# A change to a kernel

A Trainium2 kernel in Tile for eight cores. Each change is traced through the code before it is run; then its result is given, and at the end why.

## The inputs

From the reference program:

~~~python
kernel_name = 'mk_adj_preln_d1_adj_r2_1e0d8c'
_drawn_inputs = setup_float32
def setup_float32(seed: int=0):
    np.random.seed(seed)
    _w = jnp.asarray
    def _rec_inputs():
        import jax
        import jax.numpy as jnp
        _gk = jax.random.key(0)
        x = -0.0005207 + 1.001 * jax.random.normal(jax.random.fold_in(_gk, 1), (3327, 256), jnp.float32)
        _a = jax.random.bernoulli(jax.random.fold_in(_gk, 2), 0.00961827, (3327, 3327))
        _a = jnp.logical_or(_a, jnp.eye(3327, dtype=bool))
        _af = _a.astype(jnp.float32)
        _af = _af * jax.random.uniform(jax.random.fold_in(_gk, 3), (3327, 3327), jnp.float32, 0.05, 1)
        adj = _af
        return (x, adj)
    x, adj = _rec_inputs()
    def _L0_gnn_setup():
        import jax, jax.numpy as jnp
        import numpy as np
        N, D_IN, D_ATTN, STEPS, P_NUC, TAU = (2048, 256, 64, 2, 0.9, 1.0)
        LN_EPS = 1e-05
        def _xavier(key, shape):
            fan_in, fan_out = (shape[-2], shape[-1])
            lim = np.sqrt(6.0 / (fan_in + fan_out))
            return jax.random.uniform(key, shape, jnp.float32, -lim, lim)
        def _adj_from_feats(Xa, W1, W2, W3):
            Q = Xa @ W1
            K = Xa @ W3
            logits = Q @ W2 @ K.T / TAU
            idx = jnp.argsort(-logits, axis=1)
            vals = jnp.take_along_axis(logits, idx, axis=1)
            csum = jnp.cumsum(jax.nn.softmax(vals, axis=1), axis=1)
            k_i = jnp.sum(csum < P_NUC, axis=1) + 1
            ranks = jnp.arange(logits.shape[1])[None, :]
            keep_sorted = ranks < k_i[:, None]
            inv = jnp.argsort(idx, axis=1)
            keep = jnp.take_along_axis(keep_sorted, inv, axis=1)
            masked = jnp.where(keep, logits, -jnp.inf)
            return jax.nn.softmax(masked, axis=1)
        key = jax.random.key(0)
        ks = jax.random.split(key, 9)
        return {'X': jax.random.normal(ks[0], (N, D_IN), jnp.float32), 'S': jax.random.uniform(ks[1], (N, N), jnp.float32), 'W1': _xavier(ks[2], (D_IN, D_ATTN)), 'W2': _xavier(ks[3], (D_ATTN, D_ATTN)), 'W3': _xavier(ks[4], (D_IN, D_ATTN)), 'U1': _xavier(ks[5], (STEPS, D_IN, D_IN)), 'U2': _xavier(ks[6], (STEPS, D_IN, D_IN)), 'U3': _xavier(ks[7], (STEPS, D_IN, D_IN)), 'gamma': jnp.ones((D_IN,), jnp.float32), 'beta': jnp.zeros((D_IN,), jnp.float32)}
    _L0_gnn_all = _L0_gnn_setup()
    _L0_gnn_in = {k: v for k, v in _L0_gnn_all.items() if k in ('W1', 'W2', 'W3', 'U1', 'U2', 'U3', 'gamma', 'beta')}
    del _L0_gnn_all
    return {'x': x, 'adj': adj, 'L0_gnn_W1': _L0_gnn_in['W1'], 'L0_gnn_W2': _L0_gnn_in['W2'], 'L0_gnn_W3': _L0_gnn_in['W3'], 'L0_gnn_U1': _L0_gnn_in['U1'], 'L0_gnn_U2': _L0_gnn_in['U2'], 'L0_gnn_U3': _L0_gnn_in['U3'], 'L0_gnn_gamma': _L0_gnn_in['gamma'], 'L0_gnn_beta': _L0_gnn_in['beta']}
def setup_float32(seed=0):
    import zlib
    import numpy as np
    out = dict(_drawn_inputs(seed))
    spreads = {'L0_gnn_gamma': (1.0, 0.2), 'L0_gnn_beta': (0.0, 0.1)}
    factors = {}
    for name, (base, spread) in spreads.items():
        noise = np.random.default_rng([zlib.crc32(name.encode()), seed]).standard_normal(out[name].shape)
        drawn = base * np.exp(spread * noise) if base else spread * noise
        out[name] = jnp.asarray(drawn.astype(out[name].dtype))
    for name, factor in factors.items():
        out[name] = (out[name] * factor).astype(out[name].dtype)
    return out
def setup_inputs():
    return {k: jnp.asarray(v).astype(jnp.bfloat16) for k, v in setup_float32(0).items()}
~~~

## The kernel

This version passes the check below. Lines that stand in the diff are not repeated here, as marked.

~~~python
import numpy as np
import concourse.bass as bass
from concourse import mybir
from concourse.masks import make_identity
A = mybir.AluOpType
F = mybir.ActivationFunctionType
AX = mybir.AxisListType
BF = mybir.dt.bfloat16
F16 = mybir.dt.float16
F32 = mybir.dt.float32
U32 = mybir.dt.uint32
N = 3327
NP = 3328
OWN = 416
QW = 832
D = 256
DA = 64
EPS = 1e-5
PN = 0.9
# ... lines 20 to 25 stand in the diff
def input_shard_spec():
    return {}
def kernel(tc, ins, outs):
    nc = tc.nc
    out = outs[0]
    x, adj = ins["x"], ins["adj"]
    W1, W2, W3 = ins["L0_gnn_W1"], ins["L0_gnn_W2"], ins["L0_gnn_W3"]
    U1, U2, U3 = ins["L0_gnn_U1"], ins["L0_gnn_U2"], ins["L0_gnn_U3"]
    gam, bet = ins["L0_gnn_gamma"], ins["L0_gnn_beta"]
    V, S, G, PE = nc.vector, nc.scalar, nc.gpsimd, nc.tensor
    flag_np = np.ones((8, 32), np.float32)
    flag_np[7, 31] = 0.0
    flags = nc.inline_tensor(flag_np, name="rowflags")
    gm_np = (np.arange(128)[:, None] % 32 == np.arange(128)[None, :] % 32).astype(np.float32)
    gmat = nc.inline_tensor(gm_np, name="gmat")
    pid = nc.sync.partition_id()
    row0 = pid * OWN
    last = nc.s_assert_le(pid * OWN + (OWN - 1) - (pid // 7), N - 1)
    with tc.sbuf_pool(name="c", bufs=1) as cp, \
         tc.sbuf_pool(name="big", bufs=1) as bp, \
         tc.sbuf_pool(name="wt", bufs=2) as wp, \
         tc.sbuf_pool(name="w", bufs=3) as sp, \
         tc.psum_pool(name="psl", bufs=2) as pl, \
         tc.psum_pool(name="pss", bufs=2) as ps, \
         tc.psum_pool(name="psa", bufs=2) as pa:
        xo = cp.tile([128, 4, D], BF, name="xo")
        nc.sync.dma_start(out=xo[:, 0:3, :], in_=x[bass.ds(row0, 384), :].rearrange("(t p) f -> p t f", p=128))
# ... lines 53 to 63 stand in the diff
        V.memset(So[:, :, N:NP], 0.0)
        for t in range(3):
# ... lines 66 to 77 stand in the diff
        gm = cp.tile([128, 128], F32, name="gm")
        nc.scalar.dma_start(out=gm[:], in_=gmat[:, :])
        idb = cp.tile([128, 128], BF, name="idb")
        idf = cp.tile([128, 128], F32, name="idf")
        make_identity(nc, idf[:])
        V.tensor_copy(idb[:], idf[:])
        onesb = cp.tile([128, 1], BF, name="onesb")
# ... lines 85 to 91 stand in the diff
            st = sp.tile([128, 6], F32, name="lnst")
            mv = sp.tile([128, 2], F32, name="lnmv")
            rs = sp.tile([128, 2], F32, name="lnrs")
            V.bn_stats(st[:n], src)
            V.bn_aggr(mv[:n], st[:n])
# ... lines 97 to 106 stand in the diff
                for t, (o, n) in enumerate(QT):
                    PE.transpose(p[:, o:o + n], src(t, n)[:, 128 * k:128 * (k + 1)], idb[:n, :n])
                V.tensor_copy(dst[:, k, :], p[:])
# ... lines 110 to 119 stand in the diff
            pq = ps.tile([DA, OWN], F32, name="pq", tag="s")
            for k in range(2):
# ... lines 122 to 130 stand in the diff
            main, tail = shared
            inc = cc.remote_dma_broadcast_einops(main[:], src[:, 0:3, :], remote_sem=sems[0], repeat="R p t f -> S p R t f")
            cc.remote_dma_broadcast_einops(tail[:], src[0:32, 3, :], remote_sem=sems[1], repeat="R p f -> S p R f")
        def merge_tail(tail, dst):
            for g in range(4):
                eng = nc.sync
                eng.dma_start(out=dst[32 * g:32 * g + 32, :, :], in_=tail[:].rearrange("p (h g) f -> p g h f", g=4)[:, g, :, :])
        def blocks(main, tail):
# ... lines 139 to 145 stand in the diff
        with tc.collective(replica_groups=GROUPS, shared_outs=[KT0[:], HG[:], HGs[:]], sems=3) as cc:
            s = cc.sems
            cc.remote_dma_broadcast_einops(KT0[:], kT[:], remote_sem=s[0], repeat="R p f -> S p R f")
            gather_rows(snd, D, "h", (HG, HGs), s[1:], cc)
            cc.wait_inc(s[0], 16, acquire=[KT0[:]])
            cc.wait_inc(s[1], 16, acquire=[HG[:]])
            cc.wait_inc(s[2], 16, acquire=[HGs[:]])
        merge_tail(HGs, HGt)
        q2T0 = proj_q(hT, "0")
        E = bp.tile([128, 3, NP], F16, name="E")
        ED = bp.tile([128, QW], F16, name="ED")
        V.memset(E[:, :, N:NP], 0.0)
        V.memset(ED[96:128, QW - 1:QW], 0.0)
        def attention(q2T, KTg, sfx):
            KTf = KTg[:].rearrange("p r f -> p (r f)")
# ... lines 161 to 215 stand in the diff
            S.activation(ED[:, 0:QW - 1], p[:, 0:QW - 1], F.Exp, bias=nmx[:, 3:4], accum_out=td[:, 0:1])
            S.activation(ED[0:96, QW - 1:QW], p[0:96, QW - 1:QW], F.Exp, bias=nmx[0:96, 3:4], accum_out=td[0:96, 1:2])
# ... lines 218 to 293 stand in the diff
                        nb = min(8, NB - c)
                        p = ps.tile([128, 8, 128], BF, name="ptw", tag="s")
# ... lines 296 to 302 stand in the diff
                else:
                    p = ps.tile([128, 8, 128], BF, name="ptw", tag="s")
                    for j in range(6):
                        PE.transpose(p[:, j, :], Wv[:, j // 3, 128 * (j % 3):128 * (j % 3) + 128], idb[:])
                    p2 = ps.tile([128, 2, 32], F32, name="ptwd", tag="s")
                    for r in range(8):
                        q = 32 * (r % 4)
                        PE.matmul(p2[q:q + 32, r // 4, :], Wv[:, r % 2, 384:416],
                                  idb[:, 32 * (r // 2):32 * (r // 2) + 32], start=True, stop=True, tile_position=(0, q))
# ... lines 312 to 415 stand in the diff
                p = ps.tile([128, D], F32, name="pv3", tag="s")
# ... lines 417 to 423 stand in the diff
            with tc.collective(replica_groups=GROUPS, shared_outs=[KT1[:], V3G[:], V3Gs[:]], sems=3) as cc:
                s = cc.sems
                cc.remote_dma_broadcast_einops(KT1[:], kT1[:], remote_sem=s[0], repeat="R p f -> S p R f")
                gather_rows(v3, D, "v3", (V3G, V3Gs), s[1:], cc)
                cc.wait_inc(s[0], 16, acquire=[KT1[:]])
                cc.wait_inc(s[1], 16, acquire=[V3G[:]])
                cc.wait_inc(s[2], 16, acquire=[V3Gs[:]])
            merge_tail(V3Gs, V3Gt)
            q2T1 = proj_q(aT, "1")
            for qt, (o, n) in enumerate(QT):
                p = ps.tile([128, D], F32, name="pya", tag="s")
# ... lines 435 to 451 stand in the diff
            cc.wait_inc(s[0], 16, acquire=[FG[:]])
            cc.wait_inc(s[1], 16, acquire=[FGs[:]])
        for r in range(8):
            eng = nc.sync if r % 2 else nc.scalar
            eng.dma_start(out=out[r * OWN:r * OWN + 384, :].rearrange("(t p) f -> p t f", p=128), in_=FG[:, r, :, :])
        nc.sync.dma_start(out=out[0:7 * OWN, :].rearrange("(r c) f -> c r f", c=OWN)[384:416, :, :], in_=FGs[:, 0:7, :])
        nc.scalar.dma_start(out=out[7 * OWN + 384:N, :], in_=FGs[0:31, 7, :])
~~~

## The check

Each version is built for the chip and then run in the instruction-level simulator with its race detector on. The run must end, and the outputs must be finite and agree with the reference within bounds. A version can fail by a data race, a semaphore race, a deadlock, NaN or inf, wrong values, a read of memory that it has not written, or a refusal by the build. The simulator fills memory that was never written with NaN and refuses most reads of bytes that still belong to an earlier tile. Tile gives a tile its slot at its first write; tiles of one tag take their slots in the order in which the code first writes them, while other ready work may be reordered; a deadlock over slots is found when the kernel is built. The race detector takes semaphore waits and drains, with what follows from them, as order. Queue order serves between TensorE's matmuls and transposes, except in the row-tile case below; on another engine it does not order a compute instruction's write after an earlier compute instruction's read, whatever the distance. It also counts as data races, when nothing orders them, two engines on one PSUM bank and 32-partition quadrant, reads included; two matmuls from different row tiles of one tiling mode into one bank and quadrant; and two Pool instructions in which different Q7 cores both read or both write the same 16 partitions, the cores being counted from each operand's start partition. A wait on an engine's compute instruction covers its earlier compute instructions. Most reads of SBUF or PSUM bytes last written under another tensor's name are refused, padding included.

## Change 1, to the kernel above

~~~diff
--- before.py
+++ after.py
@@ -20,6 +20,8 @@
 ROUNDS = 8
 FA = 640
 NB = 26
+SPRE = 12
+WSCALE = 16384.0
 LOGSCALE = 14 * float(np.log(2.0))
 GROUPS = [list(range(8))]
 QT = [(0, 128), (128, 128), (256, 128), (384, 32)]
@@ -53,11 +55,13 @@
         nc.sync.dma_start(out=xo[0:31, 3, :], in_=x[bass.ds(row0 + 384, 31), :])
         nc.sync.dma_start(out=xo[31:32, 3, :], in_=x[bass.ds(last, 1), :])
         w1 = cp.tile([128, 2, DA], BF, name="w1")
-        w3 = cp.tile([128, 2, DA], BF, name="w3")
-        w2 = cp.tile([DA, DA], BF, name="w2")
-        nc.scalar.dma_start(out=w3[:], in_=W3[:, :].rearrange("(k p) f -> p k f", p=128))
+        w3 = cp.tile([128, 2, 2, DA], BF, name="w3")
+        w2 = cp.tile([DA, 2, DA], BF, name="w2")
+        for i in range(2):
+            nc.scalar.dma_start(out=w3[:, :, i, :], in_=W3[:, :].rearrange("(k p) f -> p k f", p=128))
         nc.scalar.dma_start(out=w1[:], in_=W1[:, :].rearrange("(k p) f -> p k f", p=128))
-        nc.scalar.dma_start(out=w2[:], in_=W2[:, :])
+        for i in range(2):
+            nc.scalar.dma_start(out=w2[:, i, :], in_=W2[:, :])
         flag = cp.tile([32, 1], F32, name="flag")
         nc.sync.dma_start(out=flag[:], in_=flags[bass.ds(pid, 1), :].rearrange("a p -> p a"))
         So = bp.tile([128, 4, NP], BF, name="So", tag="big1")
@@ -66,12 +70,12 @@
             nc.sync.dma_start(out=So[:, t, 0:N], in_=adj[bass.ds(row0 + 128 * t, 128), :])
         nc.sync.dma_start(out=So[0:31, 3, 0:N], in_=adj[bass.ds(row0 + 384, 31), :])
         nc.sync.dma_start(out=So[31:32, 3, 0:N], in_=adj[bass.ds(last, 1), :])
-        us = []
-        for nm, U in (("u1", U1), ("u2", U2), ("u3", U3)):
-            u = cp.tile([128, 2, 2, D], BF, name=nm)
-            nc.scalar.dma_start(out=u[:], in_=U[:, :, :].rearrange("s (k p) f -> p s k f", p=128))
-            us.append(u)
-        u1, u2, u3 = us
+        u12 = cp.tile([128, 2, 2, 2, D], BF, name="u12")
+        for i, U in enumerate((U1, U2)):
+            for s in range(2):
+                nc.scalar.dma_start(out=u12[:, s, :, i, :], in_=U[s, :, :].rearrange("(k p) f -> p k f", p=128))
+        u3 = cp.tile([128, 2, 2, D], BF, name="u3")
+        nc.scalar.dma_start(out=u3[:], in_=U3[:, :, :].rearrange("s (k p) f -> p s k f", p=128))
         gb = cp.tile([128, 2, D], BF, name="gb")
         nc.scalar.dma_start(out=gb[:, 0, :], in_=gam[:].partition_broadcast(128))
         nc.scalar.dma_start(out=gb[:, 1, :], in_=bet[:].partition_broadcast(128))
@@ -85,7 +89,7 @@
         V.memset(onesb[:], 1.0)
         one1 = cp.tile([1, 1], F32, name="one1")
         V.memset(one1[:], 1.0)
-        mhalf = cp.tile([128, 1], F32, name="mhalf")
+        mhalf = cp.tile([128, 4], F32, name="mhalf")
         V.memset(mhalf[:], -0.5)
         snd = cp.tile([128, 4, D], BF, name="snd")
         def ln_stats(src, n):
@@ -97,10 +101,22 @@
             V.tensor_scalar(rs[:n, 0:1], mv[:n, 1:2], EPS, None, A.add)
             G.tensor_tensor(rs[:n, 0:1], rs[:n, 0:1], mhalf[:n, 0:1], A.pow)
             return mv, rs
+        mv4 = cp.tile([128, 4, 2], F32, name="mv4")
+        V.memset(mv4[:], 1.0)
+        rs4 = cp.tile([128, 2, 4], F32, name="rs4")
         for t, (o, n) in enumerate(QT):
-            mv, rs = ln_stats(xo[:n, t, :], n)
-            V.scalar_tensor_tensor(rs[:n, 1:2], mv[:n, 0:1], -1.0, rs[:n, 0:1], A.mult, A.mult)
-            S.activation(snd[:n, t, :], xo[:n, t, :], F.Relu, bias=rs[:n, 1:2], scale=rs[:n, 0:1])
+            st = sp.tile([128, 6], F32, name="lnst")
+            V.bn_stats(st[:n], xo[:n, t, :])
+            V.bn_aggr(mv4[:n, t, :], st[:n])
+        V.tensor_scalar(rs4[:, 0, :], mv4[:, :, 1], EPS, None, A.add)
+        G.tensor_tensor(rs4[:, 0, :], rs4[:, 0, :], mhalf[:], A.pow)
+        V.scalar_tensor_tensor(rs4[:, 1, :], mv4[:, :, 0], -1.0, rs4[:, 0, :], A.mult, A.mult)
+        for t, (o, n) in enumerate(QT):
+            if t % 2 == 0:
+                S.activation(snd[:n, t, :], xo[:n, t, :], F.Relu, bias=rs4[:n, 1, t:t + 1], scale=rs4[:n, 0, t:t + 1])
+            else:
+                V.tensor_scalar(snd[:n, t, :], xo[:n, t, :], rs4[:n, 0, t:t + 1], rs4[:n, 1, t:t + 1], A.mult, A.add)
+                V.tensor_scalar(snd[:n, t, :], snd[:n, t, :], 0.0, None, A.max)
         def transpose_feat(src, dst, pool=ps, tag="s"):
             for k in range(2):
                 p = pool.tile([128, OWN], BF, name="ptr", tag=tag)
@@ -110,10 +126,10 @@
         hT = cp.tile([128, 2, OWN], BF, name="hT")
         transpose_feat(lambda t, n: snd[:n, t, :], hT)
         def proj_k(src, sfx):
-            pk = ps.tile([DA, OWN], F32, name="pk", tag="s")
+            pk = ps.tile([128, OWN], F32, name="pk", tag="s")
             for k in range(2):
-                PE.matmul(pk[:], w3[:, k, :], src[:, k, :], start=(k == 0), stop=(k == 1))
-            kT = cp.tile([DA, OWN], BF, name="kT" + sfx)
+                PE.matmul(pk[:], w3[:, k, :, :].rearrange("p a f -> p (a f)"), src[:, k, :], start=(k == 0), stop=(k == 1))
+            kT = cp.tile([128, OWN], BF, name="kT" + sfx)
             V.tensor_copy(kT[:], pk[:])
             return kT
         def proj_q(src, sfx):
@@ -122,9 +138,9 @@
                 PE.matmul(pq[:], w1[:, k, :], src[:, k, :], start=(k == 0), stop=(k == 1))
             qT = sp.tile([DA, OWN], BF, name="qT")
             S.activation(qT[:], pq[:], F.Copy)
-            pq2 = ps.tile([DA, OWN], F32, name="pq2", tag="s")
-            PE.matmul(pq2[:], w2[:], qT[:], start=True, stop=True)
-            q2T = cp.tile([DA, OWN], BF, name="q2T" + sfx)
+            pq2 = ps.tile([128, OWN], F32, name="pq2", tag="s")
+            PE.matmul(pq2[:], w2[:].rearrange("p a f -> p (a f)"), qT[:], start=True, stop=True)
+            q2T = cp.tile([128, OWN], BF, name="q2T" + sfx)
             S.activation(q2T[:], pq2[:], F.Copy)
             return q2T
         def gather_rows(src, w, sfx, shared, sems, cc):
@@ -139,7 +155,7 @@
             for b in range(NB):
                 yield b, (main[:, b // 3, b % 3, :] if b < 24 else tail[:, b - 24, :])
         kT = proj_k(hT, "0")
-        KT0 = cp.tile([DA, 8, OWN], BF, name="KT0", tag="KT")
+        KT0 = cp.tile([128, 8, OWN], BF, name="KT0", tag="KT")
         HG = bp.tile([128, 8, 3, D], BF, name="HG", tag="HG")
         HGs = bp.tile([32, 8, D], BF, name="HGs", tag="HGs")
         HGt = bp.tile([128, 2, D], BF, name="HGt", tag="HGt")
@@ -161,55 +177,62 @@
             def t_(shape, name, dt=F32):
                 return cp.tile(shape, dt, name=name + sfx, tag=name)
             nmx, T, cst = t_([128, 4], "nmx"), t_([128, 4], "T"), t_([128, 4], "cst")
-            lo, hi = t_([128, 3, 4], "lo"), t_([128, 3, 4], "hi")
-            curs = [t_([128, 4, 4], "cur0"), t_([128, 4, 4], "cur1")]
-            nts = [t_([128, 4], "nt0"), t_([128, 4], "nt1")]
+            lh, tlo = t_([128, 2, 2, 4], "lh"), t_([128, 4], "tlo")
+            curs = [t_([128, 2, 4], "cur0"), t_([128, 2, 4], "cur1")]
+            ths = [t_([128, 2, 2, 4], "th0"), t_([128, 2, 2, 4], "th1")]
             f, f2 = t_([128, 4], "f"), t_([128, 4], "f2")
             yc, m1, m2 = t_([128, 4], "yc"), t_([128, 4], "m1"), t_([128, 4], "m2")
-            dC, dG = t_([128, 2, 4], "dC"), t_([128, 2, 4], "dG")
+            dC, dG, rc = t_([128, 2, 4], "dC"), t_([128, 2, 4], "dG"), t_([128, 2, 2, 4], "rc")
             ok, nok, ge, okl = (t_([128, 4], nm, U32) for nm in ("ok", "nok", "ge", "okl"))
             pd = t_([128, 2], "pd")
             V.memset(f2[:], 0.0)
             V.memset(yc[:], 0.0)
+            def logit(p, o, n, a, b, h, g=0):
+                PE.matmul(p, q2T[64 * h:64 * h + 64, o:o + n], KTf[64 * h:64 * h + 64, a:b],
+                          start=True, stop=True, tile_position=(64 * h, 32 * g))
             def logits_d():
                 p = pl.tile([128, 1024], F32, name="plog", tag="L")
                 for g in range(4):
-                    for a, b in ((0, 512), (512, QW)):
-                        PE.matmul(p[32 * g:32 * g + 32, a:b], q2T[:, 384:416], KTf[:, g * QW + a:g * QW + b],
-                                  start=True, stop=True, tile_position=(0, 32 * g))
+                    for h, (a, b) in enumerate(((0, 512), (512, QW))):
+                        logit(p[32 * g:32 * g + 32, a:b], 384, 32, g * QW + a, g * QW + b, h, g)
                 return p
+            PM = [(c, min(c + 512, N)) for c in range(0, N, 512)]
+            PX = [(0, FA), (FA, FA + 1024), (FA + 1024, FA + 2048), (FA + 2048, N)]
+            def row_max(t):
+                m7 = sp.tile([128, 8], F32, name="m7")
+                for i, (a, b) in enumerate(PM):
+                    pm = ps.tile([128, 512], F32, name="pmx", tag="s")
+                    logit(pm[:, 0:b - a], QT[t][0], 128, a, b, i % 2)
+                    V.tensor_reduce(m7[:, i:i + 1], pm[:, 0:b - a], AX.X, A.max)
+                V.tensor_reduce(nmx[:, t:t + 1], m7[:, 0:len(PM)], AX.X, A.max)
+                V.tensor_scalar(nmx[:, t:t + 1], nmx[:, t:t + 1], -1.0, LOGSCALE, A.mult, A.add)
+            def row_exp(t):
+                t4 = sp.tile([128, 4], F32, name="t4")
+                for i, (a, b) in enumerate(PX):
+                    p = pl.tile([128, 1024], F32, name="plog", tag="L")
+                    for h, c in enumerate(range(a, b, 512)):
+                        e = min(c + 512, b)
+                        logit(p[:, c - a:e - a], QT[t][0], 128, c, e, h)
+                    S.activation(E[:, t, a:b], p[:, 0:b - a], F.Exp, bias=nmx[:, t:t + 1], accum_out=t4[:, i:i + 1])
+                V.tensor_reduce(T[:, t:t + 1], t4[:], AX.X, A.add)
+                if t == 2:
+                    V.tensor_reduce(yc[:, 2:3], t4[:, 1:4], AX.X, A.add)
+            row_max(0)
             p = logits_d()
             md = sp.tile([128, 1], F32, name="md")
             V.tensor_reduce(md[:], p[:, 0:QW], AX.X, A.max)
+            row_exp(0)
+            row_max(1)
             pt = ps.tile([1, 128], F32, name="pmt", tag="s")
             PE.matmul(pt[:], md[:], idf[:], start=True, stop=True)
             mr = sp.tile([1, 4, 32], F32, name="mr")
             V.tensor_reduce(mr[:, 0, :], pt[:].rearrange("o (g r) -> o r g", g=4), AX.X, A.max)
             V.tensor_copy(mr[:, 1:4, :], mr[:, 0:1, :].to_broadcast([1, 3, 32]))
+            row_exp(1)
+            row_max(2)
             pt2 = ps.tile([128, 1], F32, name="pmt2", tag="s")
             PE.matmul(pt2[:], mr[:].rearrange("o g r -> o (g r)"), one1[:], start=True, stop=True)
             V.tensor_scalar(nmx[:, 3:4], pt2[:], -1.0, LOGSCALE, A.mult, A.add)
-            PM = [(c, min(c + 512, N)) for c in range(0, N, 512)]
-            PX = [(0, FA), (FA, FA + 1024), (FA + 1024, FA + 2048), (FA + 2048, N)]
-            for t in range(3):
-                o = QT[t][0]
-                m7 = sp.tile([128, 8], F32, name="m7")
-                for i, (a, b) in enumerate(PM):
-                    pm = ps.tile([128, 512], F32, name="pmx", tag="s")
-                    PE.matmul(pm[:, 0:b - a], q2T[:, o:o + 128], KTf[:, a:b], start=True, stop=True)
-                    V.tensor_reduce(m7[:, i:i + 1], pm[:, 0:b - a], AX.X, A.max)
-                V.tensor_reduce(nmx[:, t:t + 1], m7[:, 0:len(PM)], AX.X, A.max)
-                V.tensor_scalar(nmx[:, t:t + 1], nmx[:, t:t + 1], -1.0, LOGSCALE, A.mult, A.add)
-                t4 = sp.tile([128, 4], F32, name="t4")
-                for i, (a, b) in enumerate(PX):
-                    p = pl.tile([128, 1024], F32, name="plog", tag="L")
-                    for c in range(a, b, 512):
-                        e = min(c + 512, b)
-                        PE.matmul(p[:, c - a:e - a], q2T[:, o:o + 128], KTf[:, c:e], start=True, stop=True)
-                    S.activation(E[:, t, a:b], p[:, 0:b - a], F.Exp, bias=nmx[:, t:t + 1], accum_out=t4[:, i:i + 1])
-                V.tensor_reduce(T[:, t:t + 1], t4[:], AX.X, A.add)
-                if t == 2:
-                    V.tensor_reduce(yc[:, 2:3], t4[:, 1:4], AX.X, A.add)
             p = logits_d()
             td = sp.tile([128, 2], F32, name="td")
             V.memset(td[:], 0.0)
@@ -218,76 +241,82 @@
             pt = ps.tile([128, 2], F32, name="ptd", tag="s")
             PE.matmul(pt[:], gm[:], td[:], start=True, stop=True)
             V.tensor_reduce(T[:, 3:4], pt[:], AX.X, A.add)
-            V.tensor_scalar(curs[0][:, 2, :], T[:], 1.0 / N, None, A.mult)
-            V.tensor_scalar(nts[0][:], T[:], -1.0 / N, None, A.mult)
+            row_exp(2)
+            V.tensor_scalar(ths[0][:, 0, 0, :], T[:], 1.0 / N, None, A.mult)
+            V.tensor_scalar(ths[0][:, 1, 0, :], T[:], -1.0 / N, None, A.mult)
             V.tensor_scalar(cst[:], T[:], PN, None, A.mult)
             V.tensor_tensor(yc[:], yc[:], cst[:], A.subtract)
-            V.tensor_scalar(lo[:, 0, :], T[:], 1.0 - PN, None, A.mult)
-            V.memset(lo[:, 1, :], float(N))
-            V.memset(lo[:, 2, :], 0.0)
-            V.tensor_scalar(hi[:, 0, :], T[:], -PN, None, A.mult)
-            V.memset(hi[:, 1, :], 0.0)
-            V.memset(hi[:, 2, :], 16385.0)
+            V.tensor_scalar(lh[:, 0, 0, :], T[:], 1.0 - PN, None, A.mult)
+            V.memset(lh[:, 0, 1, :], float(N))
+            V.memset(tlo[:], 0.0)
+            V.tensor_scalar(lh[:, 1, 0, :], T[:], -PN, None, A.mult)
+            V.memset(lh[:, 1, 1, :], 0.0)
             for r in range(ROUNDS):
-                cur, nt = curs[r % 2], nts[r % 2]
-                nxt, nnt = curs[(r + 1) % 2], nts[(r + 1) % 2]
+                cur, th = curs[r % 2], ths[r % 2]
+                nth = ths[(r + 1) % 2]
+                tp, tn = th[:, 0, 0, :], th[:, 1, 0, :]
+                C = cur[:, 1, :]
+                more = r < ROUNDS - 1
                 pdr = ps.tile([128, 2], F32, name="pdr", tag="s")
                 ja = wp.tile([128, NP], F16, name="ja", tag="ja", bufs=1)
-                S.activation(ja[:, 0:QW], ED[:], F.Relu, bias=nt[:, 3:4], accum_out=pd[:, 1:2])
+                S.activation(ja[:, 0:QW], ED[:], F.Relu, bias=tn[:, 3:4], accum_out=pd[:, 1:2])
                 for t in range(2):
                     ja = wp.tile([128, NP], F16, name="ja", tag="ja", bufs=1)
-                    S.activation(ja[:], E[:, t, :], F.Relu, bias=nt[:, t:t + 1], accum_out=f[:, t:t + 1])
+                    S.activation(ja[:], E[:, t, :], F.Relu, bias=tn[:, t:t + 1], accum_out=f[:, t:t + 1])
                 ja = wp.tile([128, NP], F16, name="ja", tag="ja", bufs=1)
-                S.activation(ja[:, 0:FA], E[:, 2, 0:FA], F.Relu, bias=nt[:, 2:3], accum_out=f[:, 2:3])
+                S.activation(ja[:, 0:FA], E[:, 2, 0:FA], F.Relu, bias=tn[:, 2:3], accum_out=f[:, 2:3])
                 jv = wp.tile([128, NP], F16, name="jv", tag="jv")
-                V.tensor_scalar(jv[:, 0:QW], ED[:], cur[:, 2, 3:4], 0.0, A.is_ge, A.add, accum_out=pd[:, 0:1])
-                V.tensor_tensor(ge[:], cur[:, 2, :], lo[:, 2, :], A.is_ge)
+                V.tensor_scalar(jv[:, 0:QW], ED[:], tp[:, 3:4], 0.0, A.is_ge, A.add, accum_out=pd[:, 0:1])
+                V.tensor_tensor(ge[:], tp, tlo[:], A.is_ge)
                 jv = wp.tile([128, NP], F16, name="jv", tag="jv")
-                V.tensor_scalar(jv[:, FA:NP], E[:, 2, FA:NP], cur[:, 2, 2:3], 0.0, A.min, A.add, accum_out=f2[:, 2:3])
+                V.tensor_scalar(jv[:, FA:NP], E[:, 2, FA:NP], tp[:, 2:3], 0.0, A.min, A.add, accum_out=f2[:, 2:3])
                 PE.matmul(pdr[:], gm[:], pd[:], start=True, stop=True)
                 for t in range(2):
                     jv = wp.tile([128, NP], F16, name="jv", tag="jv")
-                    V.tensor_scalar(jv[:], E[:, t, :], cur[:, 2, t:t + 1], 0.0, A.is_ge, A.add, accum_out=cur[:, 1, t:t + 1])
+                    V.tensor_scalar(jv[:], E[:, t, :], tp[:, t:t + 1], 0.0, A.is_ge, A.add, accum_out=C[:, t:t + 1])
                 V.tensor_tensor(m2[:], yc[:], f2[:], A.subtract)
-                V.tensor_copy(cur[:, 1, 3:4], pdr[:, 0:1])
+                V.tensor_copy(C[:, 3:4], pdr[:, 0:1])
                 V.tensor_copy(f[:, 3:4], pdr[:, 1:2])
                 jv = wp.tile([128, NP], F16, name="jv", tag="jv")
-                V.tensor_scalar(jv[:], E[:, 2, :], cur[:, 2, 2:3], 0.0, A.is_ge, A.add, accum_out=cur[:, 1, 2:3])
+                V.tensor_scalar(jv[:], E[:, 2, :], tp[:, 2:3], 0.0, A.is_ge, A.add, accum_out=C[:, 2:3])
+                V.tensor_tensor(m1[:], C, tp, A.mult)
+                if more:
+                    V.scalar_tensor_tensor(dC[:], lh[:, :, 1, :], 1e-3, C.unsqueeze(1).to_broadcast([128, 2, 4]), A.add, A.subtract)
                 V.tensor_tensor(m2[:], m2[:], f[:], A.add)
-                V.tensor_tensor(m1[:], cur[:, 1, :], cur[:, 2, :], A.mult)
-                if r < ROUNDS - 1:
-                    V.scalar_tensor_tensor(dC[:, 1, :], cur[:, 1, :], 1e-3, hi[:, 1, :], A.add, A.subtract)
-                    V.scalar_tensor_tensor(dC[:, 0, :], lo[:, 1, :], 1e-3, cur[:, 1, :], A.add, A.subtract)
+                if more:
+                    V.reciprocal(rc[:, 0, :, :], dC[:])
                 V.tensor_tensor(cur[:, 0, :], m1[:], m2[:], A.add)
-                if r < ROUNDS - 1:
-                    V.reciprocal(dC[:], dC[:])
+                if more:
+                    V.tensor_scalar(rc[:, 1, :, :], rc[:, 0, :, :], -1.0, None, A.mult)
+                    V.tensor_tensor(dG[:], lh[:, :, 0, :], cur[:, 0:1, :].to_broadcast([128, 2, 4]), A.subtract)
                 V.tensor_scalar(ok[:], cur[:, 0, :], 0.0, None, A.is_ge)
-                if r < ROUNDS - 1:
-                    V.tensor_tensor(dG[:, 1, :], cur[:, 0, :], hi[:, 0, :], A.subtract)
-                    V.tensor_tensor(dG[:, 0, :], lo[:, 0, :], cur[:, 0, :], A.subtract)
-                    V.tensor_tensor(nxt[:, 2:4, :], dG[:], dC[:], A.mult)
-                    V.copy_predicated(nxt[:, 2, :], ok[:], nxt[:, 3, :])
-                    V.tensor_scalar(nnt[:], nxt[:, 2, :], -1.0, None, A.mult)
+                if more:
+                    V.tensor_tensor(nth[:].rearrange("p s c f -> p s (c f)"), rc[:].rearrange("p s c f -> p s (c f)"),
+                                    dG[:].rearrange("p c f -> p (c f)").unsqueeze(1).to_broadcast([128, 2, 8]), A.mult)
                     V.tensor_scalar(nok[:], cur[:, 0, :], 0.0, None, A.is_lt)
+                    V.copy_predicated(nth[:, :, 0, :], ok[:].unsqueeze(1).to_broadcast([128, 2, 4]), nth[:, :, 1, :])
                 V.tensor_tensor(okl[:], ok[:], ge[:], A.mult)
-                V.copy_predicated(lo[:], okl[:].unsqueeze(1).to_broadcast([128, 3, 4]), cur[:, 0:3, :])
-                if r < ROUNDS - 1:
-                    V.copy_predicated(hi[:], nok[:].unsqueeze(1).to_broadcast([128, 3, 4]), cur[:, 0:3, :])
+                V.copy_predicated(lh[:, 0, :, :], okl[:].unsqueeze(1).to_broadcast([128, 2, 4]), cur[:])
+                V.copy_predicated(tlo[:], okl[:], tp)
+                if more:
+                    V.copy_predicated(lh[:, 1, :, :], nok[:].unsqueeze(1).to_broadcast([128, 2, 4]), cur[:])
             rw = t_([128, 4], "rw")
-            V.tensor_tensor(rw[:], lo[:, 0, :], cst[:], A.add)
+            V.tensor_tensor(rw[:], lh[:, 0, 0, :], cst[:], A.add)
             V.reciprocal(rw[:], rw[:])
-            return lo, rw
+            V.tensor_scalar(rw[:], rw[:], WSCALE, None, A.mult)
+            return tlo, rw, T
         def s_cols(v, b):
             if b < 24:
                 return [(slice(0, 128), v[:, b // 3, 128 * (b % 3):128 * (b % 3) + 128])]
             return [(slice(32 * g, 32 * g + 32), v[:, 4 * (b - 24) + g, 384:416]) for g in range(4)]
-        def weighted(lo, main, tail, sfx, sink):
+        def weighted(tlo, rw, sfx, after):
             WT = bp.tile([128, NB, OWN], BF, name="WT" + sfx, tag="big1")
             for t, (o, n) in enumerate(QT):
                 W = wp.tile([128, NP], BF, name="W", tag="jv")
+                M = wp.tile([128, NP], F16, name="M", tag="ja", bufs=1)
                 src, w = (E[:, t, :], NP) if t < 3 else (ED[:], QW)
-                V.tensor_scalar(W[:, 0:w], src, lo[:, 2, t:t + 1], None, A.is_ge)
-                V.tensor_tensor(W[:, 0:w], W[:, 0:w], src, A.mult)
+                V.tensor_scalar(M[:, 0:w], src, tlo[:, t:t + 1], rw[:, t:t + 1], A.is_ge, A.mult)
+                V.tensor_tensor(W[:, 0:w], M[:, 0:w], src, A.mult)
                 Wv = W[:, 0:w].rearrange("p (r c) -> p r c", c=OWN)
                 if t < 3:
                     for c in range(0, NB, 8):
@@ -296,7 +325,7 @@
                         for b in range(c, c + nb):
                             for q, cols in s_cols(Wv, b):
                                 PE.transpose(p[q, b - c, :], cols, idb[:])
-                        if c == 0:
+                        if c == 0 and t > 0:
                             V.tensor_copy(WT[:, c:c + nb, o:o + 128], p[:, 0:nb, :])
                         else:
                             S.activation(WT[:, c:c + nb, o:o + 128], p[:, 0:nb, :], F.Copy)
@@ -312,104 +341,117 @@
                     V.tensor_copy(WT[:, 0:24, o:o + 32].rearrange("p (g j) c -> p g j c", g=4),
                                   p[:, 0:6, :].rearrange("p j (g c) -> p g j c", g=4))
                     V.tensor_copy(WT[:, 24:26, o:o + 32], p2[:])
-                pm = pl.tile([128, D], F32, name="pxa", tag="L")
-                for b, rhs in blocks(main, tail):
-                    PE.matmul(pm[:n], WT[:, b, o:o + n], rhs, start=(b == 0), stop=(b == NB - 1))
-                sink(t, o, n, pm)
+                after(t, WT)
         V.tensor_scalar(So[0:32, 3, :], So[0:32, 3, :], flag[:], None, A.mult)
         Sov = So[:].rearrange("p t (r c) -> p t r c", c=OWN)
         ST = bp.tile([128, NB, OWN], BF, name="ST")
-        for b in range(0, NB, 2):
-            p = pa.tile([128, 2, 512], BF, name="pts", tag="a")
-            for i in range(2):
-                for t, (o, n) in enumerate(QT):
-                    for q, cols in s_cols(Sov[:n, t, :, :], b + i):
-                        PE.transpose(p[q, i, o:o + n], cols, idb[:n, :n])
-            if (b // 2) % 3 == 0:
-                S.activation(ST[:, b:b + 2, :], p[:, :, 0:OWN], F.Copy)
-            else:
-                V.tensor_copy(ST[:, b:b + 2, :], p[:, :, 0:OWN])
-        pcs = pa.tile([128, 8, 4], F32, name="pcs", tag="a")
-        for r in range(8):
-            for t in range(4):
-                cn = QT[t][1]
-                for qt, (o, n) in enumerate(QT):
-                    PE.matmul(pcs[:cn, r, t:t + 1], So[:n, qt, r * OWN + QT[t][0]:r * OWN + QT[t][0] + cn], onesb[:n, :],
-                              start=(qt == 0), stop=(qt == 3))
-        cs = cp.tile([128, 8, 4], F32, name="cs")
-        V.memset(cs[:], 0.0)
-        V.tensor_copy(cs[:, :, 0:3], pcs[:, :, 0:3])
-        V.tensor_copy(cs[0:32, :, 3:4], pcs[0:32, :, 3:4])
-        csg = cp.tile([128, 8, 4], F32, name="csg")
-        with tc.collective(replica_groups=GROUPS, shared_outs=[csg[:]], sems=1) as cc:
-            (s0,) = cc.sems
-            cc.remote_dma_broadcast_einops(csg[:], cs[:], remote_sem=s0, rearrange="R p S t -> S p R t")
-            cc.wait_inc(s0, 16, acquire=[csg[:]])
+        def s_transposes(b0, b1, idt):
+            for b in range(b0, b1, 2):
+                p = pa.tile([128, 2, 512], BF, name="pts", tag="a")
+                for i in range(2):
+                    for t, (o, n) in enumerate(QT):
+                        for q, cols in s_cols(Sov[:n, t, :, :], b + i):
+                            PE.transpose(p[q, i, o:o + n], cols, idt[:n, :n])
+                if (b // 2) % 2 == 0:
+                    S.activation(ST[:, b:b + 2, :], p[:, :, 0:OWN], F.Copy)
+                else:
+                    V.tensor_copy(ST[:, b:b + 2, :], p[:, :, 0:OWN])
+        def gate(T, name):
+            z = cp.tile([128, 1], F32, name="zero" + name)
+            G.tensor_scalar(z[:], T[:, 2:3], 0.0, None, A.mult)
+            g = cp.tile([128, 128], BF, name="idg" + name)
+            G.tensor_scalar(g[:], idb[:], z[:], None, A.add)
+            return g
+        def s_first(idg):
+            s_transposes(SPRE, NB, idg)
+            pcs = pa.tile([128, 8, 4], F32, name="pcs", tag="a")
+            for r in range(8):
+                for t in range(4):
+                    cn = QT[t][1]
+                    for qt, (o, n) in enumerate(QT):
+                        PE.matmul(pcs[:cn, r, t:t + 1], So[:n, qt, r * OWN + QT[t][0]:r * OWN + QT[t][0] + cn], onesb[:n, :],
+                                  start=(qt == 0), stop=(qt == 3))
+            cs = cp.tile([128, 8, 4], F32, name="cs")
+            V.memset(cs[:], 0.0)
+            V.tensor_copy(cs[:, :, 0:3], pcs[:, :, 0:3])
+            V.tensor_copy(cs[0:32, :, 3:4], pcs[0:32, :, 3:4])
+            csg = cp.tile([128, 8, 4], F32, name="csg")
+            with tc.collective(replica_groups=GROUPS, shared_outs=[csg[:]], sems=1) as cc:
+                (s0,) = cc.sems
+                cc.remote_dma_broadcast_einops(csg[:], cs[:], remote_sem=s0, rearrange="R p S t -> S p R t")
+                cc.wait_inc(s0, 16, acquire=[csg[:]])
+            V.tensor_reduce(rden[:, 1, :], csg[:].rearrange("p r t -> p t r"), AX.X, A.add)
+            V.memset(rden[:, 0, :], 1.0)
+            SXT = cp.tile([128, 2, OWN], BF, name="SXT")
+            for fk in range(2):
+                p = pa.tile([128, OWN], F32, name="psx", tag="a")
+                for b, rhs in blocks(HG, HGt):
+                    PE.matmul(p[:], rhs[:, 128 * fk:128 * fk + 128], ST[:, b, :], start=(b == 0), stop=(b == NB - 1))
+                V.tensor_tensor(SXT[:, fk, :], p[:], hT[:, fk, :], A.add)
+            for qt, (o, n) in enumerate(QT):
+                p = pa.tile([128, 1], F32, name="prs", tag="a")
+                for b in range(NB):
+                    PE.matmul(p[:n], ST[:, b, o:o + n], onesb[:], start=(b == 0), stop=(b == NB - 1))
+                V.tensor_copy(rden[:n, 0, qt:qt + 1], p[:n])
+            V.tensor_scalar(rden[:], rden[:], 1.0, 1e-12, A.add, A.max)
+            V.reciprocal(rden[:], rden[:])
+            for t, (o, n) in enumerate(QT):
+                p = pa.tile([128, 2, D], F32, name="pvv", tag="a")
+                for k in range(2):
+                    PE.matmul(p[:n], SXT[:, k, o:o + n], u12[:, 1, k, :, :], start=(k == 0), stop=(k == 1))
+                S.activation(vv[:n, t, 0, :], p[:n, 0, :], F.Copy, scale=rden[:n, 0, t:t + 1])
+                V.tensor_scalar(vv[:n, t, 1, :], p[:n, 1, :], rden[:n, 1, t:t + 1], None, A.mult)
+            vvf = vv[:].rearrange("p t i f -> p t (i f)")
+            with tc.collective(replica_groups=GROUPS, shared_outs=[VG[:], VGs[:]], sems=2) as cc:
+                s = cc.sems
+                gather_rows(vvf, 2 * D, "v", (VG, VGs), s, cc)
+                cc.wait_inc(s[0], 16, acquire=[VG[:]])
+                cc.wait_inc(s[1], 16, acquire=[VGs[:]])
+            merge_tail(VGs, VGt)
+            for qt, (o, n) in enumerate(QT):
+                p = pa.tile([128, 2, D], F32, name="pyb", tag="a")
+                for k in range(2):
+                    PE.matmul(p[:n], SXT[:, k, o:o + n], u12[:, 0, k, :, :], start=(k == 0), stop=(k == 1))
+                V.scalar_tensor_tensor(Y[:n, qt, :], p[:n, 0, :], rden[:n, 0, qt:qt + 1], snd[:n, qt, :], A.mult, A.add)
+                V.scalar_tensor_tensor(Y[:n, qt, :], p[:n, 1, :], rden[:n, 1, qt:qt + 1], Y[:n, qt, :], A.mult, A.add)
+        def s_second(idg):
+            for qt, (o, n) in enumerate(QT):
+                p = pa.tile([128, 2, D], F32, name="psv", tag="a")
+                PE.matmul(p[:n], idg[:n, :n], vv[:n, qt, :, :], start=True, stop=False)
+                for b, rhs in blocks(VG, VGt):
+                    PE.matmul(p[:n], ST[:, b, o:o + n], rhs, start=False, stop=(b == NB - 1))
+                for i in range(2):
+                    V.scalar_tensor_tensor(Y[:n, qt, :], p[:n, i, :], rden[:n, i, qt:qt + 1], Y[:n, qt, :], A.mult, A.add)
+                V.tensor_tensor(xb[:n, qt, :], xo[:n, qt, :], gb[:n, 1, :], A.add)
         rden = cp.tile([128, 2, 4], F32, name="rden")
-        V.tensor_reduce(rden[:, 1, :], csg[:].rearrange("p r t -> p t r"), AX.X, A.add)
-        SX = cp.tile([128, 4, D], F32, name="SX", tag="SX")
-        V.memset(rden[:, 0, :], 1.0)
-        for qt, (o, n) in enumerate(QT):
-            p = pa.tile([128, D], F32, name="psx", tag="a")
-            for b, rhs in blocks(HG, HGt):
-                PE.matmul(p[:n], ST[:, b, o:o + n], rhs, start=(b == 0), stop=(b == NB - 1))
-            V.tensor_tensor(SX[:n, qt, :], p[:n], snd[:n, qt, :], A.add)
-            p = pa.tile([128, 1], F32, name="prs", tag="a")
-            for b in range(NB):
-                PE.matmul(p[:n], ST[:, b, o:o + n], onesb[:], start=(b == 0), stop=(b == NB - 1))
-            V.tensor_copy(rden[:n, 0, qt:qt + 1], p[:n])
-        V.tensor_scalar(rden[:], rden[:], 1.0, 1e-12, A.add, A.max)
-        V.reciprocal(rden[:], rden[:])
-        X1 = cp.tile([128, 2, 4, D], BF, name="X1")
-        for i in range(2):
-            for qt, (o, n) in enumerate(QT):
-                V.tensor_scalar(X1[:n, i, qt, :], SX[:n, qt, :], rden[:n, i, qt:qt + 1], None, A.mult)
-        X1T = [cp.tile([128, 2, OWN], BF, name="X1Tf"), cp.tile([128, 2, OWN], BF, name="X1Tb")]
-        for i in range(2):
-            transpose_feat(lambda t, n, i=i: X1[:n, i, t, :], X1T[i], pa, "a")
-        vv = cp.tile([128, 4, 2 * D], BF, name="vv")
-        for t, (o, n) in enumerate(QT):
-            p = pa.tile([128, 2 * D], F32, name="pvv", tag="a")
-            for i, u in enumerate((u1, u2)):
-                for k in range(2):
-                    PE.matmul(p[:n, i * D:(i + 1) * D], X1T[i][:, k, o:o + n], u[:, 1, k, :], start=(k == 0), stop=(k == 1))
-            S.activation(vv[:n, t, :], p[:n], F.Copy)
+        vv = cp.tile([128, 4, 2, D], BF, name="vv")
         VG = bp.tile([128, 8, 3, 2 * D], BF, name="VG", tag="VG")
         VGs = bp.tile([32, 8, 2 * D], BF, name="VGs", tag="VGs")
         VGt = bp.tile([128, 2, 2 * D], BF, name="VGt", tag="VGt")
-        with tc.collective(replica_groups=GROUPS, shared_outs=[VG[:], VGs[:]], sems=2) as cc:
-            s = cc.sems
-            gather_rows(vv, 2 * D, "v", (VG, VGs), s, cc)
-            cc.wait_inc(s[0], 16, acquire=[VG[:]])
-            cc.wait_inc(s[1], 16, acquire=[VGs[:]])
-        merge_tail(VGs, VGt)
-        Y = cp.tile([128, 4, D], F32, name="Y", tag="SX")
-        for qt, (o, n) in enumerate(QT):
-            p = pa.tile([128, D], F32, name="pyb", tag="a")
-            i = 0
-            for src, u in ((X1T[0], u1), (X1T[1], u2)):
-                for k in range(2):
-                    PE.matmul(p[:n], src[:, k, o:o + n], u[:, 0, k, :], start=(i == 0), stop=(i == 3))
-                    i += 1
-            V.tensor_tensor(Y[:n, qt, :], p[:n], snd[:n, qt, :], A.add)
-            p2 = pa.tile([128, 2 * D], F32, name="psv", tag="a")
-            for b, rhs in blocks(VG, VGt):
-                PE.matmul(p2[:n], ST[:, b, o:o + n], rhs, start=(b == 0), stop=(b == NB - 1))
-            for i in range(2):
-                tmp = sp.tile([128, D], F32, name="tmpv")
-                V.tensor_tensor(tmp[:n], p2[:n, i * D:(i + 1) * D], vv[:n, qt, i * D:(i + 1) * D], A.add)
-                V.scalar_tensor_tensor(Y[:n, qt, :], tmp[:n], rden[:n, i, qt:qt + 1], Y[:n, qt, :], A.mult, A.add)
+        Y = cp.tile([128, 4, D], F32, name="Y")
         xb = cp.tile([128, 4, D], F32, name="xb")
-        for qt, (o, n) in enumerate(QT):
-            V.tensor_tensor(xb[:n, qt, :], xo[:n, qt, :], gb[:n, 1, :], A.add)
+        s_transposes(0, SPRE, idb)
         with tc.high_priority():
-            lo, rw = attention(q2T0, KT0, "s0")
-            xa = cp.tile([128, 4, D], BF, name="xa")
-            def sink0(t, o, n, pm):
-                S.activation(xa[:n, t, :], pm[:n], F.Copy, scale=rw[:n, t:t + 1])
-            weighted(lo, HG, HGt, "s0", sink0)
+            tlo, rw, T0 = attention(q2T0, KT0, "s0")
+        idg0 = gate(T0, "a")
+        s_first(idg0)
+        with tc.high_priority():
             aT = cp.tile([128, 2, OWN], BF, name="aT")
-            transpose_feat(lambda t, n: xa[:n, t, :], aT)
+            def after0(t, WT):
+                if t % 2 == 0:
+                    return
+                c0, c1 = (0, 256) if t == 1 else (256, OWN)
+                p = pl.tile([128, 2, 512], F32, name="pat", tag="L")
+                for fk in range(2):
+                    for b, rhs in blocks(HG, HGt):
+                        PE.matmul(p[:, fk, c0:c1], rhs[:, 128 * fk:128 * fk + 128], WT[:, b, c0:c1],
+                                  start=(b == 0), stop=(b == NB - 1))
+                for fk in range(2):
+                    if fk:
+                        V.tensor_scalar(aT[:, fk, c0:c1], p[:, fk, c0:c1], 1.0 / WSCALE, None, A.mult)
+                    else:
+                        S.activation(aT[:, fk, c0:c1], p[:, fk, c0:c1], F.Copy, scale=1.0 / WSCALE)
+            weighted(tlo, rw, "s0", after0)
             kT1 = proj_k(aT, "1")
             v3 = cp.tile([128, 4, D], BF, name="v3")
             for t, (o, n) in enumerate(QT):
@@ -417,7 +459,7 @@
                 for k in range(2):
                     PE.matmul(p[:n], aT[:, k, o:o + n], u3[:, 1, k, :], start=(k == 0), stop=(k == 1))
                 S.activation(v3[:n, t, :], p[:n], F.Copy)
-            KT1 = cp.tile([DA, 8, OWN], BF, name="KT1", tag="KT")
+            KT1 = cp.tile([128, 8, OWN], BF, name="KT1", tag="KT")
             V3G = bp.tile([128, 8, 3, D], BF, name="V3G", tag="HG")
             V3Gs = bp.tile([32, 8, D], BF, name="V3Gs", tag="HGs")
             V3Gt = bp.tile([128, 2, D], BF, name="V3Gt", tag="HGt")
@@ -435,17 +477,23 @@
                 for k in range(2):
                     PE.matmul(p[:n], aT[:, k, o:o + n], u3[:, 0, k, :], start=(k == 0), stop=(k == 1))
                 V.tensor_tensor(Y[:n, qt, :], p[:n], Y[:n, qt, :], A.add)
-        lo2, rw2 = attention(q2T1, KT1, "s1")
+        with tc.high_priority():
+            tlo2, rw2, T1 = attention(q2T1, KT1, "s1")
+        s_second(gate(T1, "b"))
         fin = cp.tile([128, 4, D], BF, name="fin")
         FG = bp.tile([128, 8, 3, D], BF, name="FG", tag="VG")
         FGs = bp.tile([32, 8, D], BF, name="FGs", tag="VGs")
-        def sink1(qt, o, n, pm):
+        def after1(qt, WT):
+            o, n = QT[qt]
+            pm = pl.tile([128, D], F32, name="pxa", tag="L")
+            for b, rhs in blocks(V3G, V3Gt):
+                PE.matmul(pm[:n], WT[:, b, o:o + n], rhs, start=(b == 0), stop=(b == NB - 1))
             y = sp.tile([128, D], F32, name="yf")
-            V.scalar_tensor_tensor(y[:n], pm[:n], rw2[:n, qt:qt + 1], Y[:n, qt, :], A.mult, A.add)
+            V.scalar_tensor_tensor(y[:n], pm[:n], 1.0 / WSCALE, Y[:n, qt, :], A.mult, A.add)
             mv, rs = ln_stats(y[:n], n)
             V.scalar_tensor_tensor(y[:n], y[:n], mv[:n, 0:1], gb[:n, 0, :], A.subtract, A.mult)
             V.scalar_tensor_tensor(fin[:n, qt, :], y[:n], rs[:n, 0:1], xb[:n, qt, :], A.mult, A.add)
-        weighted(lo2, V3G, V3Gt, "s1", sink1)
+        weighted(tlo2, rw2, "s1", after1)
         with tc.collective(replica_groups=GROUPS, shared_outs=[FG[:], FGs[:]], sems=2) as cc:
             s = cc.sems
             gather_rows(fin, D, "f", (FG, FGs), s, cc)
~~~

### Trace

1. The hunks in order.
 - Constants `SPRE`, `WSCALE` are added.
 - `w3`, `w2` hold two copies of the weights.
 - `u1`, `u2` become `u12`.
 - `mhalf` becomes four wide.
 - The first layer norm is batched in `mv4`, `rs4`.
 - `proj_k`, `proj_q` and KT0/KT1 grow to 128 partitions.
 - `attention` uses 64-row tiles and a new order of `row_max`, `row_exp`, `logits_d`. The search state is `lh`, `tlo`, `ths`, `rc`.
 - `weighted` scales by `rw` through `M` (tag "ja").
 - The S branch becomes `s_transposes`, `s_first`, `s_second` with a gated identity, on pool `pa`.
 - `after0` builds `aT` directly, and `after1` replaces `sink1`.

2. Are the duplicated operands written on partitions 64 to 127? `w2[:, i, :]` is loaded for i = 0, 1, so lhsT is [64, 128] and `pq2` row 64+j equals row j. `w3[:, k, :, :]` flattens to 128 columns the same way. `q2T` and `kT` are copied over all 128 partitions, and KT0 receives 128 by broadcast. `logit` slices both operands at 64h, and the tile position is (64h, 32g), which agrees with both start partitions and with the output start. Legal.

3. Do different row tiles meet in one bank and quadrant? `plog` is 1024 fp32, two banks.
 - `logits_d`: h=0 writes columns 0:512 (bank 0), h=1 writes 512:832 (bank 1).
 - `row_exp`, first trip (0, 640): h=0 takes 512 columns, h=1 takes 128 from column 512. Middle (640, 1664): 512 and 512. Last (2688, 3327): 512 and 127.
 - So bank follows h within a tile.
 - `row_max` alternates h over one-bank `pmx` tiles in tag "s", two slots. Each reuse waits for the reader of the previous tenant (`V.tensor_reduce` where that is a `pmx`), and that reader waited for its matmul. A change of row tile in a slot therefore passes through semaphores. No conflict.

4. Can the slot order of tags "L" and "s" lock up? "L" runs logits_d, row_exp(0) x4, row_exp(1) x4, logits_d, row_exp(2) x4. Each needs only `nmx` values produced through "s". "s" runs pmx x7, pmx x7, pmt, pmx x7, pmt2, ptd, then pdr x8. `pmt` needs `md`, taken from the first "L" tile, which waits on nothing later. `pmt2` needs `mr`, from `pmt`. `ptd` needs `td`, whose exps need `nmx[:, 3:4]` from `pmt2`. Every arrow points backward.

5. Does the batched layer norm read unwritten rows? `V.memset(mv4[:], 1.0)` fills rows 32:128 of t=3 before the `bn_aggr` writes, so `pow` acts on 1+EPS there. The bias is -mean*rstd. The odd t use two `tensor_scalar`, the first with fp32 pointer scalars, the second in place over identical addresses, which is not the partial overlap that the Trainium skill's VectorE page warns of. Values agree with the Relu.

6. Search algebra. Row s=0: (loG-G)/(loC+1e-3-C), as before. Row s=1: (hiG-G)/(hiC+1e-3-C) = (G-hiG)/(C-hiC-1e-3); before, the 1e-3 was added. Does the sign break it? With C-hiC = 1 the threshold lies 0.1% above the lone element, so the next count is at most hiC and G<0. `lh[:, 0]` keeps the kept set already found, so the answer stands. With C-hiC = 100 the shift is 1e-5 relative. At the first trip C ≥ 1, since the mean does not exceed the maximum, so the denominator is at least 0.999. If C equals hiC the denominator is 1e-3, never zero; a negative threshold that results has `ge` false and cannot replace `tlo`. With loC = 3327 the fp32 step near it is about 2.4e-4, so 1e-3 survives; C = 3328 gives about -0.999. No inf.

7. Layout: `nth[s, c]` is `rc[s, c] * dG[c]`, `rc[:, 1]` being the negated reciprocal. `copy_predicated` moves candidate 1 to candidate 0 where `ok`, in both signs. Trip 0 reads only `ths[0][:, s, 0, :]`, both written; trip 1 reads `ths[1]`, wholly written by `nth`; trip 7 has `more` false and writes none. Column C is filled at 0, 1, 3, 2 before `m1`. All four planes of `lh` are initialised, and so is `tlo`.

8. Is `rw[:, 3:4]` valid on 128 partitions, as the ED layout needs? T column 3 comes from `gm` times `td` on all 128 partitions, and C and f column 3 from `pdr`, likewise replicated. Yes. Range: the largest E is 16384, so a kept sum is about 16384 or more, rw is at most about 1 and at least about 3e-4, normal in fp16. W stays below about 16384 in bf16. `1.0 / WSCALE` undoes it in `after0` and `after1`.

9. `after0`: t=1 covers columns 0:256 of WT, written at t=0 and 1; t=3 covers 256:416, written at t=2 and 3. `pat` gives fk its own bank. `aT` is complete before `proj_k(aT, "1")`.

10. S branch. `SXT` is the transpose of S·h + h, from `rhs[:, 128*fk...]` as lhsT, [128, 416] fp32, 1664 bytes. Row scaling commutes with the product by U, so scaling after it by `rden` equals the old order. In `s_second`, `idg` times `vv` starts the group and S·VG adds to it; both fill 512 columns in one bank. `vv[:n]` and `Y[:n]` are written in `s_first` first. The closures' names `rden`, `vv`, `VG`, `Y`, `xb` are bound before the calls.

11. `pvv` is one bank: `S.activation(vv[:n, t, 0, :], p[:n, 0, :]...)` and `V.tensor_scalar(vv[:n, t, 1, :], p[:n, 1, :]...)` are two engines reading that bank. The Trainium skill's PSUM page counts even two reads as a collision. Does anything order them? Tile serialises any same-bank pair of two engines within a tensor, so the second waits for the first. The pair writing `aT` from `pat` reads separate banks.

12. `gate`: Pool reads T (SBUF), makes a finite zero, and adds it to `idb`; both start at partition 0, so each core keeps its own partitions. T0's reader comes before T1's first write in code order.

13. Shared slots: WT ("big1") waits for So's last readers, the gated transposes and `pcs`, which use only `pa` and need only T0. `ptw` tiles wait in "s" meanwhile, which `s_first` never takes. V3G waits for HG, whose readers are `psx` and `after0`, both earlier. `pya` waits for Y from `pyb`, also on `pa`. FG waits for VG's reader `s_second`, again on `pa`. No cycle. Space falls: X1, X1T, xa and tmpv go, SXT comes.

14. Forecast: no fault was found. The riskiest new access is the pair of engines on one `pvv` bank, closed by Tile's same-bank serialisation; next is the 64-row tiling, closed by h choosing the bank in `plog` and by the slot release in `pmx`. The left-over risk lies in slot scheduling under `high_priority` and in the left-out lines. A pass is expected.

Verdict before the run: it passes the check (chance of passing: 84 in 100).

### Result

The version passed the check.

## Why change 1 passed

A near version deadlocked:

~~~text
concourse.bass_interp.DeadlockException: Deadlock detected!
Tile FG_2247 (needed by I-2556, InstRemoteDMABroadcastHostgenTriggerAnt from kernel.py::497) is waiting for a slot of tag 'VG' of pool 'big' (bufs=1); all of that tag's slots are held by VG_259.
Tile gb_2120 (needed by I-2121, InstTensorScalarPtr from kernel.py::363) is waiting for a slot of tag 'gb' (without tag= or offset=, a tile's tag is its name) of pool 'c' (bufs=1); all of that tag's slots are held by gb_164.
Tile pxa_2458 (needed by I-2459, InstMatmult from kernel.py::490) is waiting for a slot of tag 'L' of pool 'psl' (bufs=2); all of that tag's slots are held by pxa_2294, pxa_2376.
[cut]
~~~

From that version to this one:

~~~diff
--- before.py
+++ after.py
@@ -358,7 +358,7 @@
                     V.tensor_copy(ST[:, b:b + 2, :], p[:, :, 0:OWN])
         def gate(T, name):
-            z = cp.tile([128, 1], F32, name="z" + name)
+            z = cp.tile([128, 1], F32, name="zero" + name)
             G.tensor_scalar(z[:], T[:, 2:3], 0.0, None, A.mult)
-            g = cp.tile([128, 128], BF, name="g" + name)
+            g = cp.tile([128, 128], BF, name="idg" + name)
             G.tensor_scalar(g[:], idb[:], z[:], None, A.add)
             return g
~~~

The place that could most easily have broken is a name. In pool `c` a tile without `tag=` takes its name as its tag, and `bufs=1` gives that tag one slot; the message states this rule. `gate` is called with "a" and "b". The near version's `name="g" + name` made "gb" on the second call, the tag that `gb = cp.tile([128, 2, D], BF, name="gb")` already holds. Its message names this: `gb_2120`, needed by an InstTensorScalarPtr, waits for the slot held by `gb_164`.

The old `gb` is still read later: `after1` uses `gb[:n, 0, :]` on a `y` made from `Y`, which `s_second` finishes only from a matmul group that needs `idg`. So the slot cannot be freed before the gated identity is written. VG's last reader is `s_second`, so `FG_2247` waits on `VG_259`; `FG` is first needed at kernel.py::497, where the last collective opens. The `pxa` wait likely follows, because the two holders are read by the `after1` line that needs Y from `s_second`.

`name="idg" + name` gives "idga" and "idgb", which no printed tile bears, and the slot is free at first write. The `z` rename is likely inert: no printed tile is named "za" or "zb".

On a chip. No chip run of this version is shown, and a pass in the simulator leaves that open.

The trace in hindsight. The forecast was right, but the trace did not test the riskiest point: the names that `gate` makes. Step 12 weighed only Pool operands and the reader of T0. Step 13's "No cycle" covered only shared explicit tags and left out that untagged tiles share a slot by name; its conclusion holds here because "idgb" differs from "gb". Step 14 therefore named the wrong riskiest place.

Step 6 stands: at trip 0 hiC is 0, so the denominator of its rewritten form, C-hiC-1e-3, is at least 0.999; `dC` holds the negative of that.

The run settles the doubts over slots and search values. Step 14 admits resting on left-out lines.

To carry over. When a change adds untagged tiles with composed names to a one-slot pool, expand each name, which is the tile's tag, for every call and compare it with all tags still live there; a clash makes the new tile wait for the old one's last access.
